# A change to a kernel

A Trainium2 kernel in raw Bass. Each change is traced through the code before it is run; then its result is given, and at the end why.

## The inputs

From the reference program:

~~~python
kernel_name = 'mk_perceiver_d1_seqx_r2_06c047'
~~~

The reference program's inputs, by name, type and shape:

~~~text
x: float32 [2, 128, 512]
ctx_1024: float32 [2, 2048, 512]
L0_xattn_Wq: float32 [512, 512]
L0_xattn_bq: float32 [512]
L0_xattn_Wk: float32 [512, 512]
L0_xattn_bk: float32 [512]
L0_xattn_Wv: float32 [512, 512]
L0_xattn_bv: float32 [512]
L0_xattn_Wo: float32 [512, 512]
L0_xattn_bo: float32 [512]
L0_attn_wq: float32 [512, 512]
L0_attn_bq: float32 [512]
L0_attn_wk: float32 [512, 512]
L0_attn_bk: float32 [512]
L0_attn_wv: float32 [512, 512]
L0_attn_bv: float32 [512]
L0_attn_wo: float32 [512, 512]
L0_attn_bo: float32 [512]
L0_attn_gamma: float32 [512]
L0_attn_beta: float32 [512]
L0_ffn_W_router: float32 [512, 4]
L0_ffn_W1: float32 [4, 512, 2048]
L0_ffn_b1: float32 [4, 2048]
L0_ffn_Wo: float32 [2048, 512]
L0_ffn_bo: float32 [512]
L0_ffn_ln_gamma: float32 [512]
L0_ffn_ln_beta: float32 [512]
~~~

## The kernel

This version passes the check below. Parts that the changes do not touch are left out, as marked.

~~~python
from contextlib import ExitStack
import concourse.bass as bass
from concourse import mybir
F32 = mybir.dt.float32
F32R = mybir.dt.float32r
ALU = mybir.AluOpType
ACT = mybir.ActivationFunctionType
AX = mybir.AxisListType
P = 128
KB = 1024
EPS = 1e-5
EPS_FFN = 1e-12
def perceiver_block(nc, a, out):
    B, T, D = a["x"].shape
    S = a["ctxT"].shape[0] // B * a["ctxT"].shape[3]
    H = 16
    DH = D // H
    KT = D // P
    HPG = P // DH
    G = H // HPG
    CH = a["ctxT"].shape[3]
    C = S // CH
    JT = CH // P
    NKT = S // P
    TOK = B * T
    E = a["W_router"].shape[2]
    I = a["W1"].shape[2]
    IT = I // P
    IC = I // CH
    NW1 = E * KT
    SCALE = float(DH) ** -0.5
    NH2 = B * H
    TPH = T // H
    G2 = NH2 // HPG
    assert G == JT and T == P and TPH * H == P and KT == G and IC * B == 8
    with ExitStack() as ctx:
        base = -(-nc.sbuf_base // 32) * 32
        ctx.enter_context(nc.sbuf_tensor("arena", [P, (207 * KB) // 4], F32))
        def at(name, shape, dtype, kb):
            return nc.alloc_sbuf_tensor_at(name, shape, dtype, offset=base + int(kb * KB))
        def sem(name):
            return ctx.enter_context(nc.semaphore(name))
        wkH = at("wkH", [P, KT, D], F32R, 0)
        wkL = at("wkL", [P, KT, D], F32R, 8)
        wk_raw = at("wk_raw", [P, KT, D], F32, 8)
        wvH = at("wvH", [P, KT, D], F32R, 16)
        wvL = at("wvL", [P, KT, D], F32R, 24)
        wv_raw = at("wv_raw", [P, KT, D], F32, 24)
        ctxH = [at(f"ctxH{c}", [P, KT, CH], F32R, 32 + 8 * c) for c in range(C)]
        ctxL = [at(f"ctxL{c}", [P, KT, CH], F32R, 64 + 8 * c) for c in range(C)]
        raw = [at(f"raw{c}", [P, KT, CH], F32, 64 + 8 * c) for c in range(C)]
        V = at("V", [P, NKT, D], F32, 96)
        Pm = at("Pm", [P, HPG, S], F32, 128)
        PT = at("PT", [P, 2, HPG, JT, T], F32, 160)
        Kr = at("Kr", [P, C, CH], F32, 176)
        x = at("x_sb", [P, B, D], F32, 192)
        qT = at("qT", [P, G, TOK], F32, 196)
        attnT = at("attnT", [P, G, TOK], F32, 200)
        ident = at("ident", [P, P], F32, 204)
        RT = at("RT", [P, T], F32, 204.5)
        rexp = at("rexp", [P, HPG, DH], F32, 205)
        small = at("small", [P, 384], F32, 205.5)
        wq = at("wq", [P, KT, D], F32, 160)
        xn = at("xn", [P, B, D], F32, 168)
        xnT = at("xnT", [P, KT, TOK], F32, 172)
        wS = at("wS", [P, KT, D], F32, 184)
        xbo = at("xbo", [P, D], F32, 184)
        wo1 = at("wo1", [P, KT, D], F32, 32)
        w1_qkv = [at("w1_" + n, [P, KT, D], F32, 40 + 8 * k) for k, n in enumerate("qkv")]
        woF = at("woF", [P, IT, D], F32, 96)
        wkA = at("wkA", [P, KT, D], F32, 0)
        wkB = at("wkB", [P, KT, D], F32, 8)
        def pair(name, shape, dtype, kb0, kb1):
            return [at(name + "_0", shape, dtype, kb0), at(name + "_1", shape, dtype, kb1)]
        y = [attnT[:, :, b * T:(b + 1) * T] for b in range(B)]
        yT = [qT[:, :, b * T:(b + 1) * T] for b in range(B)]
        qF = pair("qF", [P, KT, T], F32, 168, 144)
        kF = pair("kF", [P, KT, T], F32, 170, 146)
        vF = pair("vF", [P, KT, T], F32, 172, 148)
        QT2 = pair("QT2", [P, G, TPH, H], F32, 176, 150)
        KT2 = pair("KT2", [P, G, TPH, H], F32, 178, 152)
        VT2 = pair("VT2", [P, G, TPH, H], F32, 180, 154)
        V2 = pair("V2", [P, G, P], F32, 182, 156)
        P2 = pair("P2", [P, HPG, G, P], F32, 160, 128)
        PT2 = pair("PT2", [P, HPG, G, P], F32, 168, 136)
        rden = [yT[0], at("rden_1", [P, KT, P], F32, 144)]
        cN = [wkA[:, :, 0:P], at("cN_1", [P, KT, P], F32, 146)]
        cT = [wkB[:, :, 0:P], at("cT_1", [P, KT, P], F32, 158)]
        mask = [wkA[:, :, 0:P], at("mask_1", [P, E, P], F32, 52)]
        u = pair("u", [P, D], F32, 22, 182)
        ohT = pair("ohT", [E, P], F32, 22, 54)
        rows = at("rows", [P, 3, D], F32, 16)
        rowsF = at("rowsF", [P, 3, D], F32, 176)
        z = at("z", [P, NW1, T], F32, 24)
        yTH = at("yTH", [P, KT, T], F32R, 48)
        yTL = at("yTL", [P, KT, T], F32R, 50)
        zH = at("zH", [P, NW1, T], F32R, 32)
        zL = at("zL", [P, NW1, T], F32R, 40)
        RING = 4
        w1raw = [at(f"w1raw{i}", [P, I], F32, 64 + 8 * i) for i in range(RING)]
        w1H = [at(f"w1H{i}", [P, I], F32R, 128 + 16 * i) for i in range(2)]
        w1L = [at(f"w1L{i}", [P, I], F32R, 136 + 16 * i) for i in range(2)]
        b1raw = at("b1raw", [E, I], F32, 160)
        hid = pair("hid", [P, I], F32, 0, 168)
        hidT = pair("hidT", [P, IT, T], F32, 8, 56)
        uo = [at("uo_0", [P, D], F32, 24), u[1]]
        col = [0]
        def cols(n):
            col[0] += n
            assert col[0] <= 384
            return small[:, col[0] - n:col[0]]
        NLN = 5 * B
        stats = cols(NLN * 6).rearrange("p (n s) -> p n s", n=NLN)
        meanvar = cols(NLN * 2).rearrange("p (n s) -> p n s", n=NLN)
        vareps = cols(NLN)
        rstd = cols(NLN)
        minus_half = cols(1)
        bqs = cols(G)
        bias3 = cols(3 * G).rearrange("p (k g) -> p k g", k=3)
        mx = cols(2 * HPG * C).rearrange("p (k h c) -> p k h c", k=2, h=HPG)
# ... lines 121 to 132 left out
        ps = ctx.enter_context(nc.psum_tensor("ps", [P, 8, CH], F32))
        T_BANKS = (4, 5)
        K_BANK, PV_BANK = 6, 7
        SPARE = K_BANK
        QKV_BANKS = [(0, 1, SPARE), (4, 5, SPARE)]
        O2_BANKS = (SPARE, 7)
        XT_BANKS = (SPARE, 4)
        LOGIT_BANKS = (0, 5)
        MASK_BANKS = (SPARE, 6)
        OH_BANKS = (SPARE, 5)
        LN2, LN3, LN4, LN5 = (2, 5), (3, 6), (4, 7), (8, 9)
        NP = B * G
        NV = C * JT
        HALF = KT // 2
        WARM = 14
        NOT_YET = 3.0e38
# ... lines 149 to 154 left out
        def each(name):
            return [sem(f"{name}_{b}") for b in range(B)]
        xbo_in, b2_in, wr_in, wS_in, wo1_in, rows_in, rowsF_in, b1_in, woF_in, x_added = (
            sem(n) for n in ("xbo_in", "b2_in", "wr_in", "wS_in", "wo1_in", "rows_in", "rowsF_in", "b1_in", "woF_in", "x_added"))
        qkv1_in = [sem(f"qkv1_in{k}") for k in range(3)]
        w1_in = [sem(f"w1_in{i}") for i in range(RING)]
        ident_done, half_done = sem("ident_done"), sem("half_done")
        var_done, rstd_done, norm_done = sem("var_done"), sem("rstd_done"), sem("norm_done")
# ... lines 163 to 166 left out
        v_mm, v_act, v_dve = sem("v_mm"), sem("v_act"), sem("v_dve")
        s_mm, s_done = sem("s_mm"), sem("s_done")
        exp_done, t_mm = sem("exp_done"), sem("t_mm")
        pt_act, pt_dve = sem("pt_act"), sem("pt_dve")
        pv_mm, rexp_done, r_mm, r_copied, o_done = (
            sem(n) for n in ("pv_mm", "rexp_done", "r_mm", "r_copied", "o_done"))
        dve_step = sem("dve_step")
        wo_mm, yT_mm, yT_done, qkv_mm = sem("wo_mm"), sem("yT_mm"), sem("yT_done"), each("qkv_mm")
        qF_ready, kF_ready, vF_ready = each("qF_ready"), each("kF_ready"), each("vF_ready")
        q2_dve, k2_dve, k2_act, v2_dve, v2_act = each("q2_dve"), each("k2_dve"), each("k2_act"), each("v2_dve"), each("v2_act")
        s2_mm, sub2_done, exp2_done, p2T_mm, pt2_act = (
            sem("s2_mm"), each("sub2_done"), each("exp2_done"), each("p2T_mm"), each("pt2_act"))
        v2T_mm, v2_ready, pv2_mm, rden_ready, cN_ready = (
            sem("v2T_mm"), sem("v2_ready"), sem("pv2_mm"), sem("rden_ready"), sem("cN_ready"))
        cT_dve, cT_act, o2_mm, u_done = each("cT_dve"), each("cT_act"), sem("o2_mm"), sem("u_done")
        x2T_mm, x2T_done, logit_mm, logit_done, z_ready = (
            sem("x2T_mm"), sem("x2T_done"), sem("logit_mm"), sem("logit_done"), sem("z_ready"))
        mask_mm, mask_done, ohT_mm, ohT_ready = sem("mask_mm"), sem("mask_done"), sem("ohT_mm"), sem("ohT_ready")
        ones_ready, z0_done, yT_hi, yT_lo, z1_split = (
            sem(n) for n in ("ones_ready", "z0_done", "yT_hi", "yT_lo", "z1_split"))
        first_tile, w1_hi, w1_split, w1_tile = (sem(n) for n in ("first_tile", "w1_hi", "w1_split", "w1_tile"))
        w1_mm, gelu_done, hT_mm, hT_act, hT_dve = each("w1_mm"), each("gelu_done"), each("hT_mm"), each("hT_act"), each("hT_dve")
        f_mm, out_ready, stored = sem("f_mm"), sem("out_ready"), sem("stored")
        block = ctx.enter_context(nc.Block())
        @block.sync
        def _(sp):
            sp.dma_start(wk_raw[:, :, 0:P], a["xWk"][:, :, 0:P]).then_inc(wk_in, 16)
            for h in range(2):
                k = slice(HALF * h, HALF * (h + 1))
                sp.dma_start(raw[0][:, k, :], a["ctxT"][0][:, k, :]).then_inc(raw0_in[h], 16)
            sp.dma_start(bias3, a["bias3"]).then_inc(bias_in, 16)
            for h in range(2):
                k = slice(HALF * h, HALF * (h + 1))
                sp.dma_start(wv_raw[:, k, :], a["xWv"][:, k, :]).then_inc(wv_half_in[h], 16)
            sp.dma_start(x[:], a["x"].rearrange("b t d -> t b d")).then_inc(x_in, 16)
            sp.dma_start(raw[1][:], a["ctxT"][1]).then_inc(raw_in[1], 16)
            sp.dma_start(wq[:], a["xWq"]).then_inc(wq_in, 16)
            for c in range(2, C):
                sp.dma_start(raw[c][:], a["ctxT"][c]).then_inc(raw_in[c], 16)
# ... lines 206 to 210 left out
                sp.wait_ge(k_mm, C * (G - 1) + c + 1)
                sp.dma_start(raw[c][:], a["ctxT"][C + c]).then_inc(raw_in[c], 16)
            sp.wait_ge(x_added, B)
            sp.dma_start(wS[:], a["xWo"]).then_inc(wS_in, 16)
            sp.wait_ge(wo_mm, 1)
            sp.dma_start(wS[:], a["wq"]).then_inc(wS_in, 16)
            for k, w in enumerate(("wk", "wv", "wo")):
                sp.wait_ge(qkv_mm[0], k + 1)
                sp.dma_start(wS[:], a[w]).then_inc(wS_in, 16)
            sp.wait_ge(v_mm, B * NV)
            for n in range(3):
                sp.dma_start(rows[:, n, :], a["rows"][1 + n:2 + n, :].to_broadcast([P, D])).then_inc(rows_in, 16)
            w1_v = a["W1"].rearrange("e (k p) i -> (e k) p i", p=P)
            def w1_tile_in(n):
                slot, r = n % RING, n - RING
                if 0 <= r < NW1:
                    sp.wait_ge(first_tile, r + 1)
                if r >= NW1:
                    sp.wait_ge(w1_split, r - NW1 + 1)
                sp.dma_start(w1raw[slot][:], w1_v[n % NW1]).then_inc(w1_in[slot], 16)
            sp.wait_ge(k_mm, NP * C)
            w1_tile_in(0)
            sp.dma_start(wo1[:], a["xWo"]).then_inc(wo1_in, 16)
            for k, w in enumerate(("wq", "wk", "wv")):
                w1_tile_in(1 + k)
                sp.dma_start(w1_qkv[k][:], a[w]).then_inc(qkv1_in[k], 16)
            sp.wait_ge(pv_mm, NP * C)
            sp.dma_start(b1raw[:], a["b1"]).then_inc(b1_in, 16)
            for n in range(3):
                sp.dma_start(rowsF[:, n, :], a["rows"][4 + n:5 + n, :].to_broadcast([P, D])).then_inc(rowsF_in, 16)
            for n in range(RING, 2 * NW1):
                w1_tile_in(n)
                if RING <= n < RING + KT:
                    k = slice(KT * (n - RING), KT * (n - RING + 1))
                    sp.dma_start(woF[:, k, :], a["ffn_Wo"][:, k, :]).then_inc(woF_in, 16)
            for b in range(B):
                sp.wait_ge(out_ready, b + 1)
# ... lines 248 to 250 left out
        def _(pool):
            pool.memset(ident[:], 0.0).then_inc(ident_done, 1)
            pool.memset(minus_half, -0.5).then_inc(half_done, 1)
            pool.memset(ones, 1.0).then_inc(ones_ready, 1)
            for e in range(E):
                pool.memset(order[:, e:e + 1], float(E - e)).then_inc(half_done, 1)
            pool.wait_ge(ident_done, 1)
            pool.affine_select(out=ident[:], in_=ident[:], compare_op=ALU.not_equal, fill=1.0, base=0,
                               pattern=[[-1, P]], channel_multiplier=1).then_inc(ident_done, 1)
            def rsqrt(n):
                pool.wait_ge(half_done, 1 + E)
                pool.wait_ge(var_done, n + 1)
                pool.tensor_tensor(rstd[:, n:n + 1], vareps[:, n:n + 1], minus_half, ALU.pow).then_inc(rstd_done, 1)
# ... lines 264 to 267 left out
            pool.wait_ge(wk_rest_hi, 1)
            pool.tensor_tensor(wkL[:, :, P:D], wk_raw[:, :, P:D], wkH[:, :, P:D].bitcast(F32), ALU.subtract)\
                .then_inc(wk_rest_split, 1)
            pool.wait_ge(v_mm, C * JT)
            for c in range(C):
                pool.wait_ge(raw_in[c], 32 if c else 16)
                pool.tensor_copy(ctxH[c][:], raw[c][:]).then_inc(ctx_hi1, 1)
                pool.wait_ge(ctx_hi1, c + 1)
                pool.tensor_tensor(ctxL[c][:], raw[c][:], ctxH[c][:].bitcast(F32), ALU.subtract).then_inc(ctx_split1, 1)
            for n in range(B, NLN):
                rsqrt(n)
        @block.scalar
        def _(act):
            for h in range(2):
                k = slice(HALF * h, HALF * (h + 1))
                act.wait_ge(raw0_in[h], 16)
                act.copy(ctxH[0][:, k, :], raw[0][:, k, :]).then_inc(ctx0_hi, 1)
            for h in range(2):
                k = slice(HALF * h, HALF * (h + 1))
                act.wait_ge(wv_half_in[h], 16)
                act.copy(wvH[:, k, :], wv_raw[:, k, :]).then_inc(wv_hi, 1)
            def values(b, c, j):
                n = (b * C + c) * JT + j
                act.wait_ge(v_mm, n + 1)
                if b:
                    act.wait_ge(pv_mm, G * C)
                act.copy(V[:, c * JT + j, :], ps[:, T_BANKS[j % 2], :]).then_inc(v_act, 1)
            def exponentials(p, i):
                act.wait_ge(s_done, (p * C + C - 1) * HPG + i + 1)
                act.activation(Pm[:, i, :], Pm[:, i, :], ACT.Exp, bias=mx[:, p % 2, i, C - 1:C], scale=-1.0,
                               accum_out=den[:, p, i:i + 1]).then_inc(exp_done, 1)
            def probs_T(p, c, i):
                act.wait_ge(t_mm, (p * C + c) * HPG + i + 1)
                if p * C + c >= 2:
                    act.wait_ge(pv_mm, p * C + c - 1)
                act.copy(PT[:, c % 2, i, :, :].rearrange("p k t -> p (k t)"),
                         ps[:, T_BANKS[i % 2], :]).then_inc(pt_act, 1)
            def reciprocals_T(p):
                act.wait_ge(r_mm, p + 1)
                if p:
                    act.wait_ge(o_done, 2 * p)
                act.copy(RT[:], ps[:, PV_BANK, P:2 * P]).then_inc(r_copied, 1)
            for j in (0, 2):
                values(0, 0, j)
# ... lines 312 to 320 left out
            for c in range(1, C):
                for j in (0, 2):
                    values(0, c, j)
            def transposed(dst, sem_in, b, bank, sem_out):
                act.wait_ge(sem_in, b + 1)
                act.copy(dst[:], ps[:, bank, :].rearrange("p (k t) -> p k t", k=KT)).then_inc(sem_out, 1)
            def shuffle(dst, src, i, sem_out):
                for a in range(HPG):
                    act.copy(dst[DH * i:DH * (i + 1), :, :, a::HPG].rearrange("p n t m -> p m n t"),
                             src[DH * a:DH * (a + 1), :, :].rearrange("p m (n i t) -> p m n i t", i=HPG, t=TPH)[:, :, :, i, :])\
                        .then_inc(sem_out, 1)
            def features(b, k):
                dst, ready = ((qF, qF_ready), (kF, kF_ready), (vF, vF_ready))[k]
                act.wait_ge(b2_in, 16)
                act.wait_ge(qkv_mm[b], k + 1)
                for m in range(KT):
                    act.activation(dst[b][:, m, :], ps[:, QKV_BANKS[b][k], m * T:(m + 1) * T], ACT.Identity,
                                   bias=b2[:, k, m:m + 1], scale=1.0).then_inc(ready[b], 1)
                act.wait_ge(ready[b], KT)
            def exponentials2(b, i):
                act.wait_ge(sub2_done[b], i + 1)
                act.activation(P2[b][:, i, :, :], P2[b][:, i, :, :], ACT.Exp, scale=SCALE).then_inc(exp2_done[b], 1)
            def probs2_T(b, i):
                act.wait_ge(p2T_mm[b], i + 1)
                if i == 0:
                    act.wait_ge(v2_dve[b], 2 * HPG)
                    act.wait_ge(v2_act[b], 2 * HPG)
                act.copy(PT2[b][:, i, :, :].rearrange("p g t -> p (g t)"), ps[:, 4 * b + i, :]).then_inc(pt2_act[b], 1)
            def values2(b):
                act.wait_ge(v2T_mm, b + 1)
                act.copy(V2[b][:].rearrange("p g d -> p (g d)"), ps[:, 4 * b, :]).then_inc(v2_ready, 1)
            def masks(b):
                act.wait_ge(mask_mm, b + 1)
                act.copy(mask[b][:], ps[:, MASK_BANKS[b], :].rearrange("p (e t) -> p e t", e=E)).then_inc(mask_done, 1)
            def gelu(b):
                for c in range(IC):
                    act.wait_ge(w1_mm[b], c + 1)
                    act.activation(hid[b][:, c * CH:(c + 1) * CH], ps[:, 4 * b + c, :], ACT.Gelu).then_inc(gelu_done[b], 1)
            def hidden_T(b, c):
                act.wait_ge(hT_mm[b], c + 1)
                act.copy(hidT[b][:, 4 * c:4 * c + 4, :].rearrange("p k t -> p (k t)"), ps[:, 4 * b + c, :])\
                   .then_inc(hT_act[b], 1)
            def while_values(n):
                values(1, n // JT, n % JT)
            for p in range(1, NP + 1):
# ... lines 366 to 384 left out
                if p == G:
# ... lines 386 to 388 left out
                    while_values(2)
                    transposed(yT[0], yT_mm, 0, SPARE, yT_done)
                    while_values(4)
                    features(0, 0)
# ... lines 393 to 412 left out
            reciprocals_T(NP - 1)
            transposed(yT[1], yT_mm, 1, SPARE, yT_done)
            features(1, 0)
            features(1, 1)
            shuffle(KT2[1], kF[1], 3, k2_act[1])
            features(1, 2)
            shuffle(VT2[1], vF[1], 2, v2_act[1])
            shuffle(VT2[1], vF[1], 3, v2_act[1])
            for i in range(HPG):
                exponentials2(1, i)
                if i >= 2:
                    probs2_T(1, i - 2)
            probs2_T(1, 2)
            probs2_T(1, 3)
            values2(1)
            act.wait_ge(cN_ready, 2)
            for i in range(2, HPG):
                for a in range(HPG):
                    act.copy(cT[1][DH * a:DH * (a + 1), :, :]
                             .rearrange("p m (g i t) -> p m g i t", i=HPG, t=TPH)[:, :, :, i, :],
                             cN[1][DH * i:DH * (i + 1), :, :].rearrange("p g (t c) -> p g t c", t=TPH)[:, :, :, a::HPG]
                             .rearrange("p g t m -> p m g t")).then_inc(cT_act[1], 1)
            transposed(yT[1], x2T_mm, 1, XT_BANKS[1], x2T_done)
            transposed(yTH, x2T_mm, 1, XT_BANKS[1], yT_hi)
            masks(1)
            for n in range(NW1):
                k = NW1 + n
                act.wait_ge(w1_in[k % RING], 16 * (k // RING + 1))
                if n == 1:
                    act.wait_ge(cT_dve[1], 2 * HPG)
                if n >= 2:
                    act.wait_ge(w1_tile, n - 1)
                act.copy(w1H[n % 2][:], w1raw[k % RING][:]).then_inc(w1_hi, 1)
                if n == 1:
                    gelu(0)
                if n == 3:
                    hidden_T(0, 0)
                    hidden_T(0, 2)
            gelu(1)
            hidden_T(1, 0)
            hidden_T(1, 2)
        @block.vector
        def _(dve):
            steps = [0]
            def step(ins):
                steps[0] += 1
                ins.then_inc(dve_step, 1)
                dve.wait_ge(dve_step, steps[0])
            def statistics(src, eps, n):
                step(dve.bn_stats(stats[:, n, :], src))
                step(dve.bn_aggr(meanvar[:, n, :], stats[:, n, :]))
                dve.tensor_scalar(vareps[:, n:n + 1], meanvar[:, n, 1:2], eps, None, ALU.add).then_inc(var_done, 1)
            def normalize(src, dst, n):
                dve.wait_ge(rstd_done, n + 1)
                dve.tensor_scalar(dst, src, meanvar[:, n, 0:1], rstd[:, n:n + 1],
                                  ALU.subtract, ALU.mult).then_inc(norm_done, 1)
            def split(c):
                dve.wait_ge(raw_in[c], 16)
                dve.tensor_copy(ctxH[c][:], raw[c][:]).then_inc(ctx_hi, 1)
                dve.wait_ge(ctx_hi, c)
                dve.tensor_tensor(ctxL[c][:], raw[c][:], ctxH[c][:].bitcast(F32), ALU.subtract).then_inc(ctx_split, 1)
            def keys(p, c):
                n = p * C + c
                dve.wait_ge(k_mm, n + 1)
                if p:
                    dve.wait_ge(s_mm, (n - C + 1) * HPG)
                dve.tensor_scalar(Kr[:, c, :], ps[:, K_BANK, :], bias3[:, 1, p % G:p % G + 1], None,
                                  ALU.add).then_inc(k_done, 1)
            def values(b, c, j):
                n = (b * C + c) * JT + j
                dve.wait_ge(v_mm, n + 1)
                if b:
                    dve.wait_ge(pv_mm, G * C)
                dve.tensor_copy(V[:, c * JT + j, :], ps[:, T_BANKS[j % 2], :]).then_inc(v_dve, 1)
            def negative_scores(p, c):
                for i in range(HPG):
                    n = (p * C + c) * HPG + i
                    dve.wait_ge(s_mm, n + 1)
                    if p:
                        dve.wait_ge(t_mm, n - C * HPG + 1)
                    if c:
                        dve.wait_ge(s_done, n - HPG + 1)
                    dve.tensor_scalar(Pm[:, i, c * CH:(c + 1) * CH], ps[:, i, :], -1.0,
                                      mx[:, p % 2, i, c - 1:c] if c else NOT_YET, ALU.mult, ALU.min,
                                      accum_out=mx[:, p % 2, i, c:c + 1]).then_inc(s_done, 1)
            def probs_T(p, c):
                dve.wait_ge(t_mm, (p * C + c) * HPG + HPG)
                if p * C + c >= 2:
                    dve.wait_ge(pv_mm, p * C + c - 1)
                dve.tensor_copy(PT[:, c % 2, HPG - 1, :, :].rearrange("p k t -> p (k t)"),
                                ps[:, T_BANKS[1], :]).then_inc(pt_dve, 1)
            def reciprocals(p):
                dve.wait_ge(exp_done, HPG * (p + 1))
                dve.reciprocal(recip, den[:, p, :]).then_inc(rexp_done, 1)
                dve.wait_ge(rexp_done, 2 * p + 1)
                if p:
                    dve.wait_ge(r_mm, p)
                dve.tensor_copy(rexp[:], recip.rearrange("p (h o) -> p h o", o=1).to_broadcast([P, HPG, DH]))\
                   .then_inc(rexp_done, 1)
            def outputs(p):
                b, g = divmod(p, G)
                dst = attnT[:, g, b * T:(b + 1) * T]
                dve.wait_ge(r_copied, p + 1)
                dve.wait_ge(pv_mm, C * (p + 1))
                dve.tensor_tensor(dst, ps[:, PV_BANK, 0:T], RT[:], ALU.mult).then_inc(o_done, 1)
                dve.wait_ge(o_done, 2 * p + 1)
                dve.tensor_scalar(dst, dst, bias3[:, 2, g:g + 1], None, ALU.add).then_inc(o_done, 1)
            dve.wait_ge(wk_in, 16)
            step(dve.tensor_copy(wkH[:, :, 0:P], wk_raw[:, :, 0:P]))
            dve.tensor_tensor(wkL[:, :, 0:P], wk_raw[:, :, 0:P], wkH[:, :, 0:P].bitcast(F32),
                              ALU.subtract).then_inc(wk_split, 1)
            for h in range(2):
                k = slice(HALF * h, HALF * (h + 1))
                dve.wait_ge(ctx0_hi, h + 1)
                dve.tensor_tensor(ctxL[0][:, k, :], raw[0][:, k, :], ctxH[0][:, k, :].bitcast(F32),
                                  ALU.subtract).then_inc(ctx_split, 1)
            for h in range(2):
                k = slice(HALF * h, HALF * (h + 1))
                dve.wait_ge(wv_hi, h + 1)
                dve.tensor_tensor(wvL[:, k, :], wv_raw[:, k, :], wvH[:, k, :].bitcast(F32),
                                  ALU.subtract).then_inc(wv_split, 1)
            dve.wait_ge(bias_in, 16)
            keys(0, 0)
# ... lines 536 to 557 left out
            def while_values(n):
                values(1, n // JT, n % JT)
            def added_attention(b):
                dve.wait_ge(wo_mm, b + 1)
                step(dve.tensor_tensor(xb[b], ps[:, SPARE, :], xb[b], ALU.add))
                statistics(xb[b], EPS, LN2[b])
                normalize(split4(xb[b]), y[b][:], LN2[b])
            def shuffle(dst, src, i, sem_out):
                for a in range(HPG):
                    dve.tensor_copy(dst[DH * i:DH * (i + 1), :, :, a::HPG].rearrange("p n t m -> p m n t"),
                                    src[DH * a:DH * (a + 1), :, :].rearrange("p m (n i t) -> p m n i t", i=HPG, t=TPH)[:, :, :, i, :])\
                       .then_inc(sem_out, 1)
            def queries2(b):
                dve.wait_ge(qF_ready[b], KT)
                for i in range(HPG):
                    shuffle(QT2[b], qF[b], i, q2_dve[b])
            def keys2(b):
                dve.wait_ge(kF_ready[b], KT)
                for i in range(HPG - 1):
                    shuffle(KT2[b], kF[b], i, k2_dve[b])
            def values2(b, i):
                dve.wait_ge(vF_ready[b], KT)
                shuffle(VT2[b], vF[b], i, v2_dve[b])
            def softmax2(b, i):
                bank = ps[:, 4 * b + i, :].rearrange("p (g t) -> p g t", g=G)
                m = mx2[:, G * (HPG * b + i):G * (HPG * b + i + 1)]
                dve.wait_ge(s2_mm, b + 1)
                step(dve.tensor_reduce(m, bank, AX.X, ALU.max))
                dve.tensor_tensor(P2[b][:, i, :, :], bank, m.rearrange("p (g o) -> p g o", o=1).to_broadcast([P, G, P]),
                                  ALU.subtract).then_inc(sub2_done[b], 1)
            def denominators2(b):
                dve.wait_ge(pv2_mm, b + 1)
                dve.reciprocal(rden[b][:], split4(ps[:, 4 * b + 2, :])).then_inc(rden_ready, 1)
            def outputs2(b):
                dve.wait_ge(rden_ready, b + 1)
                dve.tensor_tensor(cN[b][:], split4(ps[:, 4 * b + 1, :]), rden[b][:], ALU.mult).then_inc(cN_ready, 1)
                dve.wait_ge(cN_ready, b + 1)
            def outputs2_T(b, i):
                for a in range(HPG):
                    dve.tensor_copy(cT[b][DH * a:DH * (a + 1), :, :]
                                    .rearrange("p m (g i t) -> p m g i t", i=HPG, t=TPH)[:, :, :, i, :],
                                    cN[b][DH * i:DH * (i + 1), :, :].rearrange("p g (t c) -> p g t c", t=TPH)[:, :, :, a::HPG]
                                    .rearrange("p g t m -> p m g t")).then_inc(cT_dve[b], 1)
            def residual2(b):
                dve.wait_ge(rows_in, 3 * 16)
                dve.wait_ge(norm_done, LN2[b] + 1)
                step(dve.tensor_tensor(split4(u[b][:]), y[b][:], split4(row["bo"]), ALU.add))
                step(dve.tensor_tensor(xb[b], xb[b], row["beta"], ALU.add))
            def added_output2(b):
                dve.wait_ge(o2_mm, b + 1)
                dve.tensor_tensor(u[b][:], ps[:, O2_BANKS[b], :], u[b][:], ALU.add).then_inc(u_done, 1)
                dve.wait_ge(u_done, b + 1)
            def normalized2(b):
                normalize(u[b][:], u[b][:], LN3[b])
                dve.wait_ge(norm_done, LN3[b] + 1)
                step(dve.tensor_tensor(u[b][:], u[b][:], row["gamma"], ALU.mult))
                step(dve.tensor_tensor(xb[b], xb[b], u[b][:], ALU.add))
            def logits(b):
                dve.wait_ge(logit_mm, b + 1)
                dve.tensor_copy(logit[:, b, :], ps[:, LOGIT_BANKS[b], 2 * P:2 * P + E]).then_inc(logit_done, 1)
            def router(b):
                one = slice(b, b + 1)
                wide = lambda t: t[:, one].to_broadcast([P, E])
                dve.wait_ge(half_done, 1 + E)
                dve.wait_ge(logit_done, b + 1)
                step(dve.tensor_reduce(lmax[:, one], logit[:, b, :], AX.X, ALU.max))
                step(dve.tensor_tensor(rank[:, b, :], logit[:, b, :], wide(lmax), ALU.is_ge))
                step(dve.tensor_tensor(rank[:, b, :], rank[:, b, :], order, ALU.mult))
                step(dve.tensor_reduce(rmax[:, one], rank[:, b, :], AX.X, ALU.max))
                dve.tensor_tensor(onehot[:, b, :], rank[:, b, :], wide(rmax), ALU.is_equal).then_inc(z_ready, 1)
            def onehots_T(b):
                dve.wait_ge(ohT_mm, b + 1)
                dve.tensor_copy(ohT[b][:], ps[0:E, OH_BANKS[b], 0:P]).then_inc(ohT_ready, 1)
            def masked(dst, src, b, e, sem_out):
                dve.tensor_tensor(dst[:, KT * e:KT * (e + 1), :], src, mask[b][:, e:e + 1, :].to_broadcast([P, KT, T]),
                                  ALU.mult).then_inc(sem_out, 1)
            def ffn_residual(b):
                dve.wait_ge(rowsF_in, 3 * 16)
                dve.wait_ge(norm_done, LN4[b] + 1)
                step(dve.tensor_tensor(y[b][:], y[b][:], split4(rowF["bo"]), ALU.add))
                step(dve.tensor_tensor(xb[b], xb[b], rowF["beta"], ALU.add))
            def hidden_T(b, c):
                dve.wait_ge(hT_mm[b], c + 1)
                dve.tensor_copy(hidT[b][:, 4 * c:4 * c + 4, :].rearrange("p k t -> p (k t)"), ps[:, 4 * b + c, :])\
                   .then_inc(hT_dve[b], 1)
            def finish(b):
                t = uo[b][:]
                dve.wait_ge(f_mm, b + 1)
                step(dve.tensor_tensor(split4(t), split4(ps[:, b, :]), y[b][:], ALU.add))
                statistics(t, EPS_FFN, LN5[b])
                normalize(t, t, LN5[b])
                dve.wait_ge(norm_done, LN5[b] + 1)
                step(dve.tensor_tensor(t, t, rowF["gamma"], ALU.mult))
                dve.tensor_tensor(t, xb[b], t, ALU.add).then_inc(out_ready, 1)
# ... lines 652 to 732 left out
            queries2(1)
            keys2(1)
            values2(1, 0)
            for i in range(HPG):
                softmax2(1, i)
            values2(1, 1)
            denominators2(1)
            outputs2(1)
            outputs2_T(1, 0)
            outputs2_T(1, 1)
            ffn_residual(0)
            added_output2(1)
            statistics(u[1][:], EPS, LN3[1])
            normalized2(1)
            statistics(xb[1], EPS, LN4[1])
            normalize(split4(xb[1]), y[1][:], LN4[1])
            logits(1)
            router(1)
            dve.wait_ge(yT_hi, 1)
            dve.tensor_tensor(yTL[:], split4(ps[:, XT_BANKS[1], :]), yTH[:].bitcast(F32), ALU.subtract).then_inc(yT_lo, 1)
            onehots_T(1)
            dve.wait_ge(mask_done, 2)
            dve.wait_ge(yT_lo, 1)
            def masked_both(e):
                masked(zH, yTH[:].bitcast(F32), 1, e, z1_split)
                masked(zL, yTL[:].bitcast(F32), 1, e, z1_split)
            masked_both(0)
            for n in range(NW1):
                dve.wait_ge(w1_hi, n + 1)
                if n == 1:
                    dve.wait_ge(o2_mm, 2)
                if n >= 2:
                    dve.wait_ge(w1_tile, n - 1)
                dve.tensor_tensor(w1L[n % 2][:], w1raw[(NW1 + n) % RING][:], w1H[n % 2][:].bitcast(F32),
                                  ALU.subtract).then_inc(w1_split, 1)
                if n in (1, 2, 4):
                    masked_both({1: 1, 2: 2, 4: 3}[n])
                if n == 3:
                    hidden_T(0, 1)
                    hidden_T(0, 3)
                if n == 5:
                    ffn_residual(1)
            finish(0)
            hidden_T(1, 1)
            hidden_T(1, 3)
            finish(1)
        @block.tensor
        def _(pe):
            def transposes(blocks, bank, sem_out):
                for k, block_k in enumerate(blocks):
                    last = pe.transpose(ps[:, bank, k * T:(k + 1) * T], block_k, ident[:])
                last.then_inc(sem_out, 1)
            def product(dst, pairs):
                for n, (l, r) in enumerate(pairs):
                    mm = pe.matmul(dst, l, r, start=(n == 0), stop=(n == len(pairs) - 1))
                return mm
            def keys(p, c):
                b, g = divmod(p, G)
                if b:
                    pe.wait_ge(ctx_split1, c + 1)
# ... lines 793 to 796 left out
                if p * C + c == C:
                    pe.wait_ge(wk_rest_split, 1)
                f = slice(g * P, (g + 1) * P)
                product(ps[:, K_BANK, :], [(w[:, k, f], t[:, k, :]) for k in range(KT)
                                           for w, t in ((wkH, ctxH[c]), (wkL, ctxH[c]), (wkH, ctxL[c]))]).then_inc(k_mm, 1)
            def values(b, c, j):
# ... lines 803 to 807 left out
                if b and c == 0 and j < 2:
                    pe.wait_ge(pt_act, 3 * C * G)
                    pe.wait_ge(pt_dve, C * G)
                t = slice(j * P, (j + 1) * P)
                product(ps[:, T_BANKS[j % 2], :], [(l[:, k, t], w[:, k, :]) for k in range(KT)
                                                   for l, w in ((ctxH[c], wvH), (ctxH[c], wvL), (ctxL[c], wvH))])\
                    .then_inc(v_mm, 1)
            def scores(p, c):
# ... lines 816 to 820 left out
                if p == G + 3 and c == 0:
                    pe.wait_ge(logit_done, 1)
                for i in range(HPG):
                    q = slice(DH * i, DH * (i + 1))
                    if n:
                        pe.wait_ge(s_done, (n - 1) * HPG + i + 1)
                    pe.matmul(ps[:, i, :], qT[q, g, b * T:(b + 1) * T], Kr[q, c, :], start=True, stop=True)\
                        .then_inc(s_mm, 1)
            def probs_T(p, c, i):
                pe.wait_ge(exp_done, HPG * p + i + 1)
                n = p * C + c
                if i == 0 and n:
                    pe.wait_ge(pt_act, 3 * n)
                if i == 1 and n:
                    pe.wait_ge(pt_dve, n)
                if i >= 2:
                    pe.wait_ge(pt_act, 3 * n + i - 1)
                for j in range(JT):
                    last = pe.transpose(ps[:, T_BANKS[i % 2], j * P:(j + 1) * P],
                                        Pm[:, i, c * CH + j * P:c * CH + (j + 1) * P], ident[:])
                last.then_inc(t_mm, 1)
            def weighted_values(p, c):
                n = p * C + c
                pe.wait_ge(pt_act, 3 * (n + 1))
                pe.wait_ge(pt_dve, n + 1)
                if c == 0 and p:
                    pe.wait_ge(o_done, 2 * p)
                g = p % G
                for j in range(JT):
                    for i in range(HPG):
                        q = slice(DH * i, DH * (i + 1))
                        last = pe.matmul(ps[q, PV_BANK, 0:T], V[:, c * JT + j, (HPG * g + i) * DH:(HPG * g + i + 1) * DH],
                                         PT[:, c % 2, i, j, :], start=(c == 0 and j == 0),
                                         stop=(c == C - 1 and j == JT - 1))
                last.then_inc(pv_mm, 1)
            def reciprocals_T(p):
                pe.wait_ge(rexp_done, 2 * (p + 1))
                pe.matmul(ps[:, PV_BANK, P:2 * P], rexp[:].rearrange("p h d -> p (h d)"), ident[:],
                          start=True, stop=True).then_inc(r_mm, 1)
            pe.wait_ge(ident_done, 2)
            for n in range(WARM):
                pe.matmul(ps[:, PV_BANK, 0:P], ident[:], ident[:], start=True, stop=True)
            pe.wait_ge(wk_split, 1)
            for k in range(KT):
                if k % HALF == 0:
                    pe.wait_ge(ctx_split, k // HALF + 1)
                for n, (w, t) in enumerate(((wkH, ctxH[0]), (wkL, ctxH[0]), (wkH, ctxL[0]))):
                    last = pe.matmul(ps[:, K_BANK, :], w[:, k, 0:P], t[:, k, :], start=(k == 0 and n == 0),
                                     stop=(k == KT - 1 and n == 2))
            last.then_inc(k_mm, 1)
            pe.wait_ge(wv_split, 2)
            for j in range(JT):
# ... lines 873 to 888 left out
            def while_values(n):
                values(1, n // JT, n % JT)
            def attention_out(b):
                pe.wait_ge(o_done, 2 * G * (b + 1))
                if b:
                    pe.wait_ge(wo1_in, 16)
                    pe.wait_ge(ohT_ready, 1)
                else:
                    pe.wait_ge(wS_in, 16)
                    pe.wait_ge(k_done, C * (G + 1))
                w = wo1 if b else wS
                product(ps[:, SPARE, :], [(attnT[:, k, b * T:(b + 1) * T], w[:, k, :]) for k in range(KT)])\
                    .then_inc(wo_mm, 1)
            def tokens_T(b):
                pe.wait_ge(norm_done, LN2[b] + 1)
                transposes([y[b][:, k, :] for k in range(KT)], SPARE, yT_mm)
            def features(b, k):
# ... lines 906 to 914 left out
                for m in range(KT):
                    last = product(ps[:, QKV_BANKS[b][k], m * T:(m + 1) * T],
                                   [(w[:, kt, m * P:(m + 1) * P], yT[b][:, kt, :]) for kt in range(KT)])
                last.then_inc(qkv_mm[b], 1)
            def scores2(b):
                pe.wait_ge(q2_dve[b], HPG * HPG)
                pe.wait_ge(k2_dve[b], (HPG - 1) * HPG)
                pe.wait_ge(k2_act[b], HPG)
                pe.wait_ge(vF_ready[b], KT)
                for g in range(G):
                    for i in range(HPG):
                        q = slice(DH * i, DH * (i + 1))
                        last = pe.matmul(ps[:, 4 * b + i, g * P:(g + 1) * P],
                                         QT2[b][q, g, :, :].rearrange("p t c -> p (t c)"),
                                         KT2[b][q, g, :, :].rearrange("p t c -> p (t c)"), start=True, stop=True)
                last.then_inc(s2_mm, 1)
            def probs2_T(b, i):
                pe.wait_ge(exp2_done[b], i + 1)
                for g in range(G):
                    last = pe.transpose(ps[:, 4 * b + i, g * P:(g + 1) * P], P2[b][:, i, g, :], ident[:])
                last.then_inc(p2T_mm[b], 1)
            def values2_T(b):
                pe.wait_ge(v2_dve[b], 2 * HPG)
                pe.wait_ge(v2_act[b], 2 * HPG)
                pe.wait_ge(pt2_act[b], 1)
                transposes([VT2[b][:, g, :, :].rearrange("p t c -> p (t c)") for g in range(G)], 4 * b, v2T_mm)
            def outputs2(b):
                pe.wait_ge(ones_ready, 1)
                pe.wait_ge(v2_ready, b + 1)
                pe.wait_ge(pt2_act[b], HPG)
# ... lines 945 to 949 left out
                for g in range(G):
                    for i in range(HPG):
                        q = slice(DH * i, DH * (i + 1))
                        last = pe.matmul(ps[q, 4 * b + 2, g * P:(g + 1) * P], ones, PT2[b][:, i, g, :],
                                         start=True, stop=True)
                last.then_inc(pv2_mm, 1)
            def attention2_out(b):
                pe.wait_ge(wS_in, 16 * 5)
                pe.wait_ge(cT_dve[b], HPG * (2 if b else HPG))
                if b:
                    pe.wait_ge(cT_act[b], 2 * HPG)
                else:
                    pe.wait_ge(k_done, C * (G + 2))
                product(ps[:, O2_BANKS[b], :], [(cT[b][:, k, :], wS[:, k, :]) for k in range(KT)]).then_inc(o2_mm, 1)
            def normalized_T(b):
                pe.wait_ge(norm_done, LN4[b] + 1)
                if not b:
                    pe.wait_ge(k_done, C * (G + 3))
                transposes([y[b][:, k, :] for k in range(KT)], XT_BANKS[b], x2T_mm)
            def logits(b):
                pe.wait_ge(wr_in, 16)
                pe.wait_ge(x2T_done, b + 1)
                if not b:
                    pe.wait_ge(s_done, (G + 3) * C * HPG)
                product(ps[:, LOGIT_BANKS[b], 2 * P:2 * P + E], [(yT[b][:, k, :], wr[:, k, :]) for k in range(KT)])\
                    .then_inc(logit_mm, 1)
            def masks(b):
                pe.wait_ge(z_ready, b + 1)
                if not b:
                    pe.wait_ge(k_done, C * NP)
                for e in range(E):
                    last = pe.matmul(ps[:, MASK_BANKS[b], e * T:(e + 1) * T], onehot[:, b, e:e + 1].to_broadcast([P, P]),
                                     ident[:], start=True, stop=True)
                last.then_inc(mask_mm, 1)
            def onehots_T(b):
                if not b:
                    pe.wait_ge(mask_done, b + 1)
                pe.transpose(ps[0:E, OH_BANKS[b], 0:P], onehot[:, b, :], ident[:]).then_inc(ohT_mm, 1)
            def first_experts(n):
                if n == 0:
                    pe.wait_ge(s_done, NP * C * HPG)
                pe.wait_ge(z0_done, n // KT + 1)
                pe.wait_ge(w1_in[n % RING], 16 * (n // RING + 1))
                for c in range(IC):
                    last = pe.matmul(ps[:, c, :], z[:, n, :], w1raw[n % RING][:, c * CH:(c + 1) * CH],
                                     start=(n == 0), stop=False)
                last.then_inc(first_tile, 1)
            def expert_bias(b):
                pe.wait_ge(b1_in, 16)
                pe.wait_ge(ohT_ready, b + 1)
                for c in range(IC):
                    pe.matmul(ps[:, 4 * b + c, :], ohT[b][:], b1raw[:, c * CH:(c + 1) * CH], start=False, stop=True)\
                        .then_inc(w1_mm[b], 1)
            def second_experts(n):
                if n == 0:
                    pe.wait_ge(ohT_ready, 2)
                    pe.wait_ge(mask_done, 2)
                    pe.wait_ge(yT_lo, 1)
                pe.wait_ge(z1_split, 2 * (n // KT + 1))
                pe.wait_ge(w1_split, n + 1)
                wH, wL = w1H[n % 2], w1L[n % 2]
                for c in range(IC):
                    cc = slice(c * CH, (c + 1) * CH)
                    dst = ps[:, 4 + c, :]
                    pe.matmul(dst, zH[:, n, :], wH[:, cc], start=(n == 0), stop=False)
                    pe.matmul(dst, zH[:, n, :], wL[:, cc], start=False, stop=False)
                    last = pe.matmul(dst, zL[:, n, :], wH[:, cc], start=False, stop=False)
                last.then_inc(w1_tile, 1)
            def hidden_T(b, c):
                pe.wait_ge(gelu_done[b], c + 1)
                transposes([hid[b][:, (4 * c + k) * P:(4 * c + k + 1) * P] for k in range(KT)], 4 * b + c, hT_mm[b])
            def ffn_out(b, c):
                pe.wait_ge(woF_in, 16 * KT)
                if c == 0 and b:
                    pe.wait_ge(hT_dve[0], 1)
                pe.wait_ge(hT_dve[b] if c % 2 else hT_act[b], c // 2 + 1)
                for k in range(KT * c, KT * (c + 1)):
                    last = pe.matmul(ps[:, b, :], hidT[b][:, k, :], woF[:, k, :], start=(k == 0), stop=(k == IT - 1))
                if c == KT - 1:
                    last.then_inc(f_mm, 1)
            for p in range(1, NP + 1):
                more = p < NP
                late = p >= 2 and p != G + 1
                if p == NP:
                    onehots_T(0)
# ... lines 1035 to 1148 left out
ROWS = ("L0_xattn_bo", "L0_attn_bo", "L0_attn_beta", "L0_attn_gamma",
        "L0_ffn_bo", "L0_ffn_ln_beta", "L0_ffn_ln_gamma")
def kernel(**inputs):
# ... lines 1152 to 1155 left out
    B, T, D = v["x"].shape
    CH = 512
    def tiles(w):
        return w.reshape(-1, P, w.shape[-1]).transpose(1, 0, 2)
# ... lines 1160 to 1174 left out
    for name, t in laid.items():
        t = np.ascontiguousarray(t)
        arrays["in_" + name] = t
        aps[name] = nc.dram_tensor("in_" + name, t.shape, mybir.dt.from_np(t.dtype), kind="ExternalInput").ap()
    out = nc.dram_tensor("out_dram", (B, T, D), F32, kind="ExternalOutput").ap()
# ... lines 1180 to 1183 left out
~~~

## The check

Each version is built for the chip and then run in the instruction-level simulator with its race detector on. The run must end, and the outputs must be finite and agree with the reference within bounds. A version can fail by a data race, a semaphore race, a deadlock, NaN or inf, wrong values, a read of memory that it has not written, or a refusal by the build. The simulator fills memory that was never written with NaN and refuses most reads of bytes that still belong to an earlier tile.

## Change 1, to the kernel above

~~~diff
--- before.py
+++ after.py
@@ -51,6 +51,8 @@
         raw = [at(f"raw{c}", [P, KT, CH], F32, 64 + 8 * c) for c in range(C)]
         V = at("V", [P, NKT, D], F32, 96)
         Pm = at("Pm", [P, HPG, S], F32, 128)
+        PmR = at("PmR", [P, HPG, S], F32R, 128)
+        identR = at("identR", [P, P], F32R, 204)
         PT = at("PT", [P, 2, HPG, JT, T], F32, 160)
         Kr = at("Kr", [P, C, CH], F32, 176)
         x = at("x_sb", [P, B, D], F32, 192)
@@ -836,8 +838,8 @@
                 if i >= 2:
                     pe.wait_ge(pt_act, 3 * n + i - 1)
                 for j in range(JT):
-                    last = pe.transpose(ps[:, T_BANKS[i % 2], j * P:(j + 1) * P],
-                                        Pm[:, i, c * CH + j * P:c * CH + (j + 1) * P], ident[:])
+                    last = pe.transpose(ps[:, T_BANKS[i % 2], j * P:(j + 1) * P].bitcast(F32R),
+                                        PmR[:, i, c * CH + j * P:c * CH + (j + 1) * P], identR[:])
                 last.then_inc(t_mm, 1)
             def weighted_values(p, c):
                 n = p * C + c
~~~

### Trace

1. The diff, hunk by hunk.
- Hunk 1 adds `PmR`, [P, HPG, S] in F32R at 128 KB, the same place as `Pm`, and `identR`, [P, P] in F32R at 204 KB, the same place as `ident`.
- Hunk 2 changes attention-1 `probs_T` on the PE. Its output `ps[:, T_BANKS[i % 2], ...]` is viewed as F32R, its data comes from `PmR`, and its identity is `identR`. The waits and `t_mm` are unchanged.

2. Space and layout. HPG = P // DH. The assert `G == JT` with CH = 512 gives G = 4, so HPG = 4 (H = 16) and DH = 32, D = 512. `Pm` runs from 128 to 160 KB, where `PT` starts, so at most 32 KB, S ≤ 2048. `PmR` has the same shape and a 4-byte element, so every index reaches the same byte. `identR` is 512 bytes, 204 to 204.5 KB, ending where `RT` starts. No new bytes are taken.

3. Who writes the `identR` bytes? Pool does, under the name `ident`: `pool.memset(ident[:], 0.0)`, then `affine_select` with `ident_done` reaching 2. The PE executes `pe.wait_ge(ident_done, 2)` before its warm matmuls, ahead of every transpose. The bytes are 0.0 and 1.0, and both survive any mantissa rounding. No instruction writes under the name `identR`, but memory is physical and the bytes are written. Closed by that wait.

4. Who writes the `PmR` bytes? DVE `negative_scores` fills `Pm[:, i, c*CH:(c+1)*CH]`, and ACT `exponentials` rewrites `Pm[:, i, :]` with `.then_inc(exp_done, 1)`.
- First trip, p = 0, c = 0, i = 0: the PE waits `exp_done >= 1`, which is the increment of that very activation. Columns 0 to 511 are read.
- Middle trip, p = 3, i = 2: it waits `exp_done >= 15`, the fifteenth activation.
- Last, p = 7 (NP = B*G = 8 with B = 2), i = 3: it waits 32.
Closed by `pe.wait_ge(exp_done, HPG * p + i + 1)`.

5. Does the alias lose the write-after-read side? The next head group's DVE write of `Pm` waits `t_mm >= n - C*HPG + 1`, where n - C*HPG is the same c and i of the previous p. The transpose through `PmR` still ends in `last.then_inc(t_mm, 1)` after its four blocks. The Trainium skill's TensorE page says matmuls complete in program order, so the increment on the last covers the other three. Ordered by address as before.

6. PSUM side. Banks 4 and 5 are written in 128-column slices. Viewing F32 as F32R keeps 4 bytes and the same offsets, and four slices fill 2 KiB. The Trainium skill's PSUM page says a transpose writes the input dtype uncast, so an F32R output beside an F32R input is the consistent form, and without the view the two dtypes would differ. The narrow-element pairing hazard is for 1- and 2-byte elements and does not arise at 4 bytes. Reuse: i = 0 waits `pt_act >= 3*n`, i = 1 waits `pt_dve >= n`, i = 2 and 3 wait `pt_act >= 3*n + 1` and `3*n + 2`. All are untouched, so a shorter transpose cannot overrun a reader.

7. Operand legality. Data and identity are both F32R in SBUF, starting at partition 0, 128 by 128, at 4-byte aligned addresses. The kernel already gives the PE F32R operands such as `wkH`, but those are written under an F32R destination. `PmR` holds plain fp32 written by ACT as F32. Could the builder demand that a reduced-precision operand was produced rounded? The Trainium skill does not say, and no printed line shows such a demand. This stays the open risk for the build; a separately named tensor has no unrounded producer under its own name.

8. Values. Does F32R damage the probabilities? The identity entries are exact, and a transpose moves data without accumulation. If the bits pass through, `PT` is identical. If the path were to round instead, each probability would carry a small relative error, averaged over S keys. The denominator `den` is summed from the unrounded exponentials, so such errors would not cancel exactly, but they would be zero-mean and small. The hi/lo splits on keys, values and experts show that precision matters here, chiefly for the one-hot router, yet a pure move has no product to lose. ACT and DVE read the bank as F32, the same bits.

9. Neighbours. `weighted_values` still takes F32 `V` and F32 `PT`, no mixed dtype. `reciprocals_T` and `transposes` keep `ident`, F32 with F32. No matmul mixes the two types.

10. Weighing. No race, deadlock or unwritten read follows from the change. The riskiest new access is the PE read of `PmR`, closed for ordering by `pe.wait_ge(exp_done, HPG * p + i + 1)`. The remaining doubts are a builder rule on unrounded F32R input first, and rounding in the router second. The forecast is a pass.

Verdict before the run: it passes the check (chance of passing: 66 in 100).

### Result

The version read memory that it had not written, or went out of bounds.

~~~text
RuntimeError: Attempt to read data for sbuf tensor identR_70 (id: 28) accessed memory that's potentially conflicting with
  - ident_76 (line 40, 
~~~

## Trying a fix

The message, which is cut after `line 40,`, refuses a read made under the name `identR` because the bytes conflict with `ident`. Numbers 70 and 76 are parts of the tensor names, and 28 is the id of `identR`. Pool fills those 512 bytes at 204 KB through `ident[:]`, by `memset` and `affine_select`; the PE waits for both by `ident_done`, so order is not at fault. Nothing writes through `identR`, so the bytes still belong to `ident` when the changed `pe.transpose` reads them. Change 1's second name set this off. `PmR` likewise has no writer under its own name: DVE and ACT write only `Pm`. The repair is to read both operands under the names of their writers while keeping F32R. A `bitcast`, as on `wkH`, does that; writing under two names would only spoil the F32 reads.

~~~diff
--- before.py
+++ after.py
@@ -52,6 +52,4 @@
         V = at("V", [P, NKT, D], F32, 96)
         Pm = at("Pm", [P, HPG, S], F32, 128)
-        PmR = at("PmR", [P, HPG, S], F32R, 128)
-        identR = at("identR", [P, P], F32R, 204)
         PT = at("PT", [P, 2, HPG, JT, T], F32, 160)
         Kr = at("Kr", [P, C, CH], F32, 176)
@@ -840,5 +838,6 @@
                 for j in range(JT):
                     last = pe.transpose(ps[:, T_BANKS[i % 2], j * P:(j + 1) * P].bitcast(F32R),
-                                        PmR[:, i, c * CH + j * P:c * CH + (j + 1) * P], identR[:])
+                                        Pm[:, i, c * CH + j * P:c * CH + (j + 1) * P].bitcast(F32R),
+                                        ident[:].bitcast(F32R))
                 last.then_inc(t_mm, 1)
             def weighted_values(p, c):
~~~

Both reads now go through the tensors that own the bytes, so the conflict goes for `ident`. Offsets, four-byte elements, waits and the `t_mm` count stay, and two allocations disappear without any change of space. The new risk is a build rule that an F32R operand must have a producer that rounds, since `Pm` and `ident` are written as F32. A smaller risk is rounding in the transpose. A pass is likelier than either. Chance of passing: 72 in 100.

The patched version was refused by the build.

~~~text
DOES NOT COMPILE: [INTERNAL_ERROR] [NCC_INLA001] Unhandled exception with message: === BIR verification failed ===
Reason: Instruction output is consumed by FP32r matmult I-2507 but is not rounded to FP32r
Instruction: I-266
Opcode: TensorScalarAffineSelect
Instruction Source: (TensorScalarAffineSelect: I-266)Source Kernel "kernel:"File "kernel.py",line 258
Output index: 0
Argument AP:
Access Pattern: [[128,128],[1,128]]
Offset: 0
Memory Location: {ident_74}@SB<0,225408>(128x512)#Internal DebugInfo: <ident_74||[128, 128]>
[cut]
~~~

### A second try, on top of the first

The run stopped at the build, so it does not show whether the simulator now accepts the two `bitcast` reads; the first patch fell short of a rule that the second names had hidden. The message, cut after its first frames, says that I-266, the `TensorScalarAffineSelect` at line 258 writing `ident`, is consumed by FP32r matmult I-2507 without being rounded to FP32r. That is Pool's `affine_select` with `out=ident[:]`. Change 1's F32R operands set the rule off. `Pm` has the same slip twice: `negative_scores` on DVE and `exponentials` on ACT both write it as F32. The repair must give all three writers an F32R output on the same bytes. The `memset` comes before I-266 and was not the one named, so it stays. Every address, count and wait can remain.

~~~diff
--- before.py
+++ after.py
@@ -256,5 +256,5 @@
                 pool.memset(order[:, e:e + 1], float(E - e)).then_inc(half_done, 1)
             pool.wait_ge(ident_done, 1)
-            pool.affine_select(out=ident[:], in_=ident[:], compare_op=ALU.not_equal, fill=1.0, base=0,
+            pool.affine_select(out=ident[:].bitcast(F32R), in_=ident[:], compare_op=ALU.not_equal, fill=1.0, base=0,
                                pattern=[[-1, P]], channel_multiplier=1).then_inc(ident_done, 1)
             def rsqrt(n):
@@ -295,5 +295,5 @@
             def exponentials(p, i):
                 act.wait_ge(s_done, (p * C + C - 1) * HPG + i + 1)
-                act.activation(Pm[:, i, :], Pm[:, i, :], ACT.Exp, bias=mx[:, p % 2, i, C - 1:C], scale=-1.0,
+                act.activation(Pm[:, i, :].bitcast(F32R), Pm[:, i, :], ACT.Exp, bias=mx[:, p % 2, i, C - 1:C], scale=-1.0,
                                accum_out=den[:, p, i:i + 1]).then_inc(exp_done, 1)
             def probs_T(p, c, i):
@@ -493,5 +493,5 @@
                     if c:
                         dve.wait_ge(s_done, n - HPG + 1)
-                    dve.tensor_scalar(Pm[:, i, c * CH:(c + 1) * CH], ps[:, i, :], -1.0,
+                    dve.tensor_scalar(Pm[:, i, c * CH:(c + 1) * CH].bitcast(F32R), ps[:, i, :], -1.0,
                                       mx[:, p % 2, i, c - 1:c] if c else NOT_YET, ALU.mult, ALU.min,
                                       accum_out=mx[:, p % 2, i, c:c + 1]).then_inc(s_done, 1)
~~~

All three printed writers now round to F32R, which is what the build asked for, and the identity's 0.0 and 1.0 stay exact. Three risks remain: the build may reject F32R output from `affine_select` or also name the `memset`; a left-out line may write either tensor; and rounded scores and probabilities, beside an unrounded `den`, may flip a router choice. Semaphores and space are unchanged. Together these leave the result close to even. Chance of passing: 54 in 100.

The patched version passed the check.

The pass confirms that F32R transposes run with the writers' own names and rounded writers; it was not run on a chip. The patch cures both faults and keeps the change, but gives up fp32 scores and probabilities in `Pm`. For the first fault only the names of the reads changed, since they reach the same bytes; for the second the writers now round. "All three printed writers now round" miscounts: `memset`, a fourth, stays F32. "Which is what the build asked for" goes beyond the message, which names `affine_select` alone; no run tested the DVE and ACT hunks separately. "The repair must give all three writers an F32R output" is not shown either, for the same reason.

## Why change 1 failed

The first rule comes from the stated check: most reads are refused while their bytes belong to another tensor, whatever the offset and size. Before the change, each transpose read `Pm` and `ident` under the names that their writers used.

The second rule comes from the build, as its message puts it: an instruction whose output an FP32r matmult consumes must round that output to FP32r, though the `memset` of `ident` passed as F32. It counts for a transpose too, although a transpose only moves data. Before the change the F32 operands did not fall under it. With `PmR` and `identR` the writers stood under other names than the reads, and the build let the version through; the `bitcast` reads tied them together.

On a chip the bytes would be there, by the code: the offsets match, and `ident_done` and `exp_done` order the writes before the read. Whether an F32R transpose moves unrounded fp32 bits exactly is not run.

The trace in hindsight. Step 3 went wrong. It noted that "No instruction writes under the name `identR`" and closed with "memory is physical and the bytes are written". That assumed the checker tracks addresses only, although the check says the simulator "refuses most reads of bytes that still belong to an earlier tile".

Step 4 leaves the same question open for `PmR`. It proves the order through `exp_done` but never asks under which name the bytes were written.

Step 7 asked the right question about rounding, and the first try's refusal answered it: the build does make that demand. But the step counted having "no unrounded producer under its own name" as a comfort, when that missing producer was the first fault and hid the second. Step 10 says "No race, deadlock or unwritten read follows from the change", which is false by the check's rule, and its remaining doubts leave the alias out.

The printed code showed the contrast. Where the kernel reads F32R data as F32 it keeps the name, as in `wkH[:, :, 0:P].bitcast(F32)`. Where names share bytes, as `wkL` with `wk_raw`, `wkL` is itself written before the PE reads it. The printed writes of the F32R tensors that the PE reads have F32R outputs.

Step 8's statement that rounding would be small and zero-mean was not measured; the pass of the patched version shows only that its rounding of scores and probabilities stays within the bounds. The counts in steps 4 and 6 hold.

To carry over. When a change adds a second allocation over live bytes to view them in another dtype, look for a write under that new name before its first read. Correct semaphores and equal offsets do not satisfy a checker that tracks which tensor owns the bytes. When the view is F32R and feeds a matmul or transpose, look also at whether the instructions whose outputs it consumes round to F32R.
